# A change to a kernel

A Trainium2 kernel in raw Bass. Each change is traced through the code before it is run; then its result is given, and at the end why.

## The inputs

From the reference program:

~~~python
kernel_name = 'mk_cond_seq_d2_seqx_r2_79ede9'
~~~

The reference program's inputs, by name, type and shape:

~~~text
x: float32 [64, 128, 512]
cond_2048: float32 [64, 1024]
mask_BxSx1_fk1: float32 [64, 128, 1]
mask_BxS_ff1: float32 [64, 128]
L0_cond_ln_w: float32 [512]
L0_cond_ln_b: float32 [512]
L0_cond_Wq: float32 [512, 512]
L0_cond_bq: float32 [512]
L0_cond_Wk: float32 [512, 512]
L0_cond_bk: float32 [512]
L0_cond_Wv: float32 [512, 512]
L0_cond_bv: float32 [512]
L0_cond_W_emb: float32 [1024, 1024]
L0_cond_b_emb: float32 [1024]
L0_cond_ln2_w: float32 [512]
L0_cond_ln2_b: float32 [512]
L0_cond_W_out: float32 [512, 512]
L0_cond_b_out: float32 [512]
L1_cond_norm_w: float32 [512]
L1_cond_norm_b: float32 [512]
L1_cond_q_w: float32 [512, 512]
L1_cond_q_b: float32 [512]
L1_cond_k_w: float32 [512, 512]
L1_cond_k_b: float32 [512]
L1_cond_v_w: float32 [512, 512]
L1_cond_v_b: float32 [512]
L1_cond_emb_w: float32 [1024, 1024]
L1_cond_emb_b: float32 [1024]
L1_cond_sb_norm_w: float32 [512]
L1_cond_sb_norm_b: float32 [512]
L1_cond_out_w: float32 [512, 512]
L1_cond_out_b: float32 [512]
~~~

## The kernel

This version passes the check below. Parts that the changes do not touch are left out, as marked.

~~~python
from contextlib import ExitStack
from itertools import islice, zip_longest
import concourse.bass as bass
from concourse import mybir
F32 = mybir.dt.float32
F32R = mybir.dt.float32r
ALU = mybir.AluOpType
ACT = mybir.ActivationFunctionType
AX_X = mybir.AxisListType.X
P = 128
PAIR = 2
RING = 3
BIG = -1000000.0
EPS = 1e-5
def load_rows(sp, x, xr, pair, slot, arrived):
    sp.dma_start(xr[:, slot], x[bass.ds(pair * PAIR, PAIR)].rearrange("b t d -> t b d")).then_inc(arrived, 16)
def seq(per, pair, k):
    return pair * per + k
def f32(ap):
    return ap.bitcast(F32)
# ... lines 21 to 25 left out
def build(nc, T, out):
    x_d, cond_d = T["x"], T["cond_2048"]
    B, S, D = x_d.shape
    TE = cond_d.shape[1]
    NP = B // PAIR
    C = D // P
    H0, H1 = 8, 16
    HC = H1 // C
# ... lines 34 to 39 left out
    with root:
# ... lines 41 to 44 left out
        ps = [root.enter_context(nc.psum_tensor(f"bank{i}", [P, 512], F32)) for i in range(8)]
# ... lines 46 to 48 left out
        m.ident = sb("ident", [P, P])
# ... lines 50 to 64 left out
        m.xn = sb("xn", [P, PAIR, D])
        m.xT_hi = sb("xT_hi", [P, C, PAIR, P], F32R)
        m.xT_lo = sb("xT_lo", [P, C, PAIR, P], F32R)
# ... lines 68 to 87 left out
        m.rows = sb("rows", [P, D + RING * PAIR * P], F32R)
# ... lines 89 to 118 left out
        e = [{n: sem(f"l{l}_emb_{n}") for n in ("in0", "in1", "in2", "in3", "ps", "rows", "T_ps", "scale",
# ... lines 120 to 123 left out
        emb = [Embedding(nc, e[l], emb_w[l], m.cond_T, m.half_gain[:, l], m.half_shift[:, l], m.ident,
# ... lines 125 to 128 left out
        opening = first_steps(nc, m, s0, ps, T, sem, emb[0], x_d, x_in[0], mask_d, vec_rows, vcol, B, D, C, KE)
# ... lines 130 to 132 left out
def first_steps(nc, m, s, ps, T, sem, emb, x_d, x_in, mask_d, vec_rows, vcol, B, D, C, KE):
    Q, K, V, O = range(4)
# ... lines 135 to 147 left out
    half = C * D
# ... lines 149 to 155 left out
    X_BANKS = (6, 7)
# ... lines 157 to 180 left out
    def sync(sp):
        for dst, src in loads:
            sp.dma_start(dst, src).then_inc(small_in, 16)
# ... lines 184 to 190 left out
        for dst, src in loads2:
            sp.dma_start(dst, src).then_inc(small_in2, 16)
# ... lines 193 to 200 left out
    def gpsimd(pool):
        nc.gpsimd.memset(m.ident[:], 0.0).then_inc(made, 1)
# ... lines 203 to 229 left out
        for c in range(C):
            nc.gpsimd.tensor_tensor(m.w_lo[:, O, c, :], raw[O][:, c, :], f32(m.w_hi[:, O, c, :]),
                                    ALU.subtract).then_inc(s["out_lo"], 1)
        pool.wait_ge(s["out_lo"], C)
        yield
    def scalar(act):
        def high(n):
            act.wait_ge(raw_in[n], 16)
            if n == O:
                nc.scalar.activation(m.w_hi[:, n], raw[n], ACT.Copy).then_inc(s["split_hi"], C)
            else:
                for c in range(C):
                    nc.scalar.activation(m.w_hi[:, n, c, :], raw[n][:, c, :], ACT.Copy,
                                         scale=vcol("L0_cond_ln_w", c)).then_inc(s["split_hi"], 1)
        def part(k):
# ... lines 245 to 247 left out
            nc.scalar.activation(SPOTS[k], ps[PART_BANKS[k]][:, :], ACT.Copy).then_inc(part_out, 1)
        act.wait_ge(vec_ps, 1)
        nc.scalar.activation(m.vec[:, 0:2 * C], ps[4][:, 0:2 * C], ACT.Copy).then_inc(vec_ready, 1)
        act.wait_ge(mask_ps, 1)
        nc.scalar.activation(m.mask_col[:], ps[5][:, 0:2 * B].rearrange("p (l b) -> p l b", l=2),
                             ACT.Copy).then_inc(vec_ready, 1)
        act.wait_ge(mask_ps, 2)
        nc.scalar.activation(m.mask_off[:], ps[2][:, 0:B], ACT.Copy).then_inc(mask_off_ready, 1)
        act.wait_ge(mask_step, 6)
        act.wait_ge(made, ONES)
        for pair in range(2):
            for n, rows in enumerate((mask_hi, mask_lo)):
                r = 64 + 32 * n
                act.dma_start(f32(mask_rows[r:r + 1, pair, :]).rearrange("o (b t) -> o b t", b=PAIR),
                              f32(rows[pair * PAIR:(pair + 1) * PAIR, 0, :])).then_inc(s["masks_in"], 16)
        act.wait_ge(vec_ready, 2)
        high(K)
        for b in range(PAIR):
            act.wait_ge(s["xT_ps"], b + 1)
            nc.scalar.activation(m.xT_hi[:, :, b, :], ps[X_BANKS[b]][:, :].rearrange("p (c t) -> p c t", c=C),
                                 ACT.Copy).then_inc(s["xT_hi"], 1)
# ... lines 269 to 271 left out
        nc.scalar.activation(cond_tanh, cond, ACT.Tanh, scale=0.5).then_inc(tanh_ready, 1)
# ... lines 273 to 277 left out
        nc.scalar.activation(m.cond_T[:], ps[6][:, 0:KE * B].rearrange("p (k b) -> p k b", k=KE),
                             ACT.Copy, scale=0.5).then_inc(cond_ready, 1)
        act.wait_ge(vec_ps, 2)
        nc.scalar.activation(m.vec[:, 2 * C:n_vec], ps[7][:, 0:n_vec - 2 * C],
                             ACT.Copy).then_inc(vec_ready, 1)
        yield
    def vector(dve):
# ... lines 285 to 305 left out
        nc.vector.tensor_tensor(mask_lo, mask_in, f32(mask_hi), ALU.subtract).then_inc(mask_step, 1)
# ... lines 307 to 320 left out
        for b in range(PAIR):
            nc.vector.tensor_scalar(m.xn[:, b], m.xr[:, 0, b], m.mv[:, b, 0:1], m.rstd[:, b:b + 1], ALU.subtract,
                                    ALU.mult).then_inc(s["xn"], 1)
        low(K, range(C))
        for b in range(PAIR):
            dve.wait_ge(s["xT_hi"], b + 1)
            nc.vector.tensor_tensor(m.xT_lo[:, :, b, :], ps[X_BANKS[b]][:, :].rearrange("p (c t) -> p c t", c=C),
                                    f32(m.xT_hi[:, :, b, :]), ALU.subtract).then_inc(s["xT_lo"], 1)
# ... lines 329 to 334 left out
        nc.vector.tensor_tensor(key_bias[32:33, :], m.key_row, f32(key_bias[0:1, :]),
                                ALU.subtract).then_inc(s["key_bias"], 1)
# ... lines 337 to 348 left out
    def tensor(pe):
# ... lines 350 to 363 left out
        nc.tensor.transpose(ps[4][:, 0:2 * C], vec_in, m.ident[0:2 * C, 0:2 * C]).then_inc(vec_ps, 1)
# ... lines 365 to 368 left out
        nc.tensor.transpose(ps[2][:, 0:B], mask_in[:, 1, :], m.ident[0:B, 0:B]).then_inc(mask_ps, 1)
        for b in range(PAIR):
            pe.wait_ge(s["xn"], b + 1)
# ... lines 372 to 374 left out
            last.then_inc(s["xT_ps"], 1)
# ... lines 376 to 388 left out
        pe.wait_ge(s["xT_lo"], PAIR)
# ... lines 390 to 394 left out
        nc.tensor.transpose(ps[7][:, 0:rest], vec_in2, m.ident[0:rest, 0:rest]).then_inc(vec_ps, 1)
# ... lines 396 to 405 left out
class Embedding:
# ... lines 407 to 409 left out
        self.half_gain, self.half_shift, self.ident = half_gain, half_shift, ident
        self.bias, self.norm_gain, self.norm_shift = columns
        self.B, self.D, self.C, self.KE = B, D, C, KE
        self.wide = 2 * D // self.PARTS
    def room(self, parts, spare):
        B, C, D = self.B, self.C, self.D
        self.parts = [r.rearrange("p (k f) -> p k f", k=self.KE) for r in parts]
        self.rows = spare[:, 0:D]
# ... lines 418 to 423 left out
    def products(self, pe, bank):
        last = None
        for q in range(0, self.PARTS, 2):
            for t in range(2):
                pe.wait_ge(self.s[f"in{q + t}"], 16)
            at = q // 2 * self.wide
            for k in range(self.KE):
                for t in range(2):
                    last = self.nc.tensor.matmul(bank[self.B * t:self.B * t + self.B, at:at + self.wide],
                                                 self.cond_T[:, k, :], self.parts[q + t][:, k, :], start=(k == 0),
                                                 stop=(k == self.KE - 1), tile_position=(0, self.B * t))
                yield
        last.then_inc(self.s["ps"], 1)
    def copy_rows(self, dve, bank):
        dve.wait_ge(self.s["ps"], 1)
        self.nc.vector.tensor_copy(self.rows, bank[:, :]).then_inc(self.s["rows"], 1)
    def turned(self, pe, bank):
        pe.wait_ge(self.s["rows"], 1)
        for c in range(self.C):
            last = self.nc.tensor.transpose(bank[:, c * P:(c + 1) * P], self.rows[:, c * P:(c + 1) * P], self.ident[:])
        last.then_inc(self.s["T_ps"], 1)
    def leave_bank(self, dve, bank):
        nc, B, C = self.nc, self.B, self.C
        dve.wait_ge(self.s["T_ps"], 1)
        for c in range(C):
            at = (c % 2) * P + (c // 2) * B
            nc.vector.tensor_scalar(self.one_scale[:, c, :], bank[:, at:at + B], self.bias[c], 1.0, ALU.add, ALU.add)
            last = nc.vector.tensor_scalar(self.shift[:, c, :], bank[:, self.wide + at:self.wide + at + B],
                                           self.bias[C + c], None, ALU.add)
        last.then_inc(self.s["scale"], 1)
    def gains(self, dve):
        nc, C = self.nc, self.C
        dve.wait_ge(self.s["scale"], 1)
# ... lines 457 to 461 left out
        last.then_inc(self.s["scale"], 1)
        dve.wait_ge(self.s["scale"], 2)
        nc.vector.tensor_scalar(self.half_shift, self.shift, 0.5, None, ALU.mult).then_inc(self.s["done"], 1)
def project_rows(nc, w_hi, w_lo, m, a_hi, a_lo, b, bank, C):
    for c in range(C):
        yield nc.tensor.matmul(bank[:, :], a_hi[:, c, b, :], w_hi[:, m, c, :], start=(c == 0), stop=False)
        yield nc.tensor.matmul(bank[:, :], a_lo[:, c, b, :], w_hi[:, m, c, :], start=False, stop=False)
        yield nc.tensor.matmul(bank[:, :], a_hi[:, c, b, :], w_lo[:, m, c, :], start=False, stop=(c == C - 1))
def project_features(nc, w_hi, w_lo, m, f, a_hi, a_lo, dst, C, first, last=True):
    fs = slice(f * P, (f + 1) * P)
    for c in range(C):
# ... lines 473 to 478 stand in the diff
        pass
    return last
def several(n, steps):
    while list(islice(steps, n)):
        yield
def woven(one, other, n=None):
    for _ in islice(zip_longest(one, other), n):
        pass
def bodies(eng, NP, body, before=None):
# ... lines 488 to 498 left out
def layer0(nc, ctx, m, s, s1, ps, T, emb, opening, second, x_d, x1_d, x_in, mask_d, B, NP, D, C, H, DH):
    Q, K, V, O = range(4)
# ... lines 501 to 505 left out
    w_hi, w_lo, ident, bias_all, mask_col, xr = m.w_hi, m.w_lo, m.ident, m.bias_all, m.mask_col, m.xr
    half_gain, half_shift, eps, neg_half, seen = m.half_gain, m.half_shift, m.eps, m.neg_half, m.seen
    xn, xT_hi, xT_lo, stats, mv, ve, rstd = m.xn, m.xT_hi, m.xT_lo, m.stats, m.mv, m.ve, m.rstd
# ... lines 509 to 531 left out
    LAST_O_BANKS = (5, 7)
    block = ctx.enter_context(nc.Block())
    @block.sync
    def _(sp):
# ... lines 536 to 546 left out
        def body(i, first, more, last):
# ... lines 548 to 557 left out
            if first:
                sp.wait_ge(emb.s["ps"], 1)
# ... lines 560 to 571 left out
    def _(pool):
# ... lines 573 to 579 left out
        def end(prev):
            pool.wait_ge(s["y_var"], seq(1, prev, 1))
            inverse_root(0, mv_y, ve_y, rstd_y, s["y_var_eps"], s["y_rstd"], prev)
            pool.wait_ge(emb.s["done"], 1)
# ... lines 584 to 588 left out
        def low_parts(prev):
            for b in range(PAIR):
                pool.wait_ge(s["h_hi"], seq(PAIR, prev, b + 1))
                nc.gpsimd.tensor_tensor(h_lo[:, :, b, :], hs[:, b], f32(h_hi[:, :, b, :]),
                                        ALU.subtract).then_inc(s["h_lo"], 1)
        def residual(pair, slot):
            pool.wait_ge(s["xn"], seq(PAIR, pair, PAIR))
# ... lines 596 to 634 left out
    def _(dve):
# ... lines 636 to 639 left out
        def row_stats(pair, slot):
            dve.wait_ge(x_in, seq(16, pair, 16))
            for b in range(PAIR):
                nc.vector.bn_stats(stats[:, b], xr[:, slot, b]).then_inc(s["stats"], 1)
# ... lines 644 to 648 left out
        def norm(pair, slot):
            dve.wait_ge(s["rstd"], seq(1, pair, 1))
            for b in range(PAIR):
                nc.vector.tensor_scalar(xn[:, b], xr[:, slot, b], mv[:, b, 0:1], rstd[:, b:b + 1], ALU.subtract,
                                        ALU.mult).then_inc(s["xn"], 1)
        def x_low(pair, banks):
            for b in range(PAIR):
                dve.wait_ge(s["xT_hi"], seq(PAIR, pair, b + 1))
                nc.vector.tensor_tensor(xT_lo[:, :, b, :], banks[b][:, :].rearrange("p (c t) -> p c t", c=C),
                                        f32(xT_hi[:, :, b, :]), ALU.subtract).then_inc(s["xT_lo"], 1)
# ... lines 659 to 668 left out
        def end_add(prev, slot, b, bank):
            if isinstance(prev, int) and prev > 0 and b == 0:
                dve.wait_ge(stored, seq(16 * PAIR, prev - 1, 16 * PAIR))
            dve.wait_ge(s["o_ps"], seq(PAIR, prev, b + 1))
            dve.wait_ge(s["x_biased"], seq(1, prev, 1))
            nc.vector.tensor_tensor(x1[:, b], ps[bank][:, :], xr[:, slot, b], ALU.add).then_inc(s["x1"], 1)
# ... lines 675 to 680 left out
        def query_shift(i, b):
# ... lines 682 to 687 left out
            nc.vector.tensor_tensor(q3, q3, q_max[:, b].unsqueeze(2).broadcast_to([P, H, DH]),
                                    ALU.subtract).then_inc(s["q_less"], 1)
        def values(i, b):
            dve.wait_ge(s["v_bias"], seq(1, i, 1))
            dve.wait_ge(s["v_ps"], seq(PAIR, i, b + 1))
# ... lines 693 to 699 left out
        def weights_of(i):
            for b in range(PAIR):
# ... lines 702 to 705 left out
                for r in range(2):
                    rows = slice(DH * r, DH * r + DH)
# ... lines 708 to 710 left out
        def outputs(i):
            for b in range(PAIR):
                banks = ((4, 5), (6, 7))[b]
# ... lines 714 to 790 left out
    def _(act):
        def x_high(pair, banks):
            for b in range(PAIR):
                act.wait_ge(s["xT_ps"], seq(PAIR, pair, b + 1))
                nc.scalar.activation(xT_hi[:, :, b, :], banks[b][:, :].rearrange("p (c t) -> p c t", c=C),
                                     ACT.Copy).then_inc(s["xT_hi"], 1)
# ... lines 797 to 808 left out
        def gates(prev, some):
            act.wait_ge(s["gains"], seq(1, prev, 1))
            for b in some:
                act.wait_ge(s["z_ps"], seq(PAIR, prev, b + 1))
                for c in range(C):
                    last = nc.scalar.activation(g[:, b, c, :], ps[6 + b][:, c * P:(c + 1) * P], ACT.Identity,
                                                scale=gains[:, 0, c, b:b + 1], bias=gains[:, 1, c, b:b + 1])
# ... lines 816 to 820 left out
        def h_high(prev):
            for b in range(PAIR):
                act.wait_ge(s["silu"], seq(PAIR, prev, b + 1))
                nc.scalar.activation(h_hi[:, :, b, :], hs[:, b], ACT.Copy).then_inc(s["h_hi"], 1)
        def query_T(i):
            for b in range(PAIR):
                act.wait_ge(s["q_tr"], seq(PAIR, i, b + 1))
                nc.scalar.activation(qT[:, b], ps[(6, 4)[b]][:, :].rearrange("p (c t) -> p c t", c=C),
                                     ACT.Copy).then_inc(s["qT"], 1)
# ... lines 830 to 860 left out
    def _(pe):
# ... lines 862 to 865 left out
        def x_transposed(pair):
            for b in range(PAIR):
                pe.wait_ge(s["xn"], seq(PAIR, pair, b + 1))
                for c in range(C):
                    last = nc.tensor.transpose(ps[2 + b][:, c * P:(c + 1) * P], xn[:, b, c * P:(c + 1) * P], ident[:])
                last.then_inc(s["xT_ps"], 1)
        def z_transposed(prev):
            for b in range(PAIR):
                pe.wait_ge(s["z"], seq(PAIR, prev, b + 1))
                for c in range(C):
                    last = nc.tensor.transpose(ps[6 + b][:, c * P:(c + 1) * P], z[:, b, c * P:(c + 1) * P], ident[:])
                last.then_inc(s["z_ps"], 1)
        def out_rows(prev, b, bank):
            pe.wait_ge(s["h_lo"], seq(PAIR, prev, b + 1))
            done = None
            for done in project_rows(nc, w_hi, w_lo, O, h_hi, h_lo, b, ps[bank], C):
                yield
            done.then_inc(s["o_ps"], 1)
# ... lines 884 to 893 left out
        def body(i, first, more, last):
# ... lines 895 to 903 left out
            pe.wait_ge(s["xT_lo"], seq(PAIR, i, PAIR))
# ... lines 905 to 913 left out
            for f in range(C):
                if first and f % 2 == 0:
                    continue
                if f == 2:
                    pe.wait_ge(emb.s["scale"], 1)
# ... lines 919 to 926 left out
            for b in range(PAIR):
# ... lines 928 to 931 left out
                run(project_rows(nc, w_hi, w_lo, Q, xT_hi, xT_lo, b, ps[2 + b], C)).then_inc(s["q_ps"], 1)
            if first:
                next(start)
            for b in range(PAIR):
                run(project_rows(nc, w_hi, w_lo, V, xT_hi, xT_lo, b, ps[4 + b], C)).then_inc(s["v_ps"], 1)
# ... lines 937 to 950 left out
            for b in range(PAIR):
                if b == 1 and not last:
                    pe.wait_ge(s["xT_lo"], seq(PAIR, i + 1, PAIR))
                elif b == 1:
                    pe.wait_ge(s1["xT_lo"], PAIR)
                pe.wait_ge(s["k_rows"], seq(PAIR, i, b + 1))
                pe.wait_ge(s["qT"], seq(PAIR, i, b + 1))
                for c in range(C):
                    for r in range(2):
                        rows = slice(DH * r, DH * r + DH)
                        done = nc.tensor.matmul(ps[A_BANKS[b]][rows, c * DV:(c + 1) * DV], k_rows[:, b, c, rows],
                                                v[:, b, 2 * c + r, :], start=True, stop=True,
                                                tile_position=(0, DH * r))
# ... lines 964 to 967 left out
            for b in range(PAIR):
                banks = ((4, 5), (6, 7))[b]
                pe.wait_ge(s["att"], seq(PAIR, i, b + 1))
                for c in range(C):
                    done = nc.tensor.matmul(ps[banks[c // 2]][:, (c % 2) * DY:(c % 2 + 1) * DY], qT[:, b, c, :],
# ... lines 973 to 980 left out
        z_transposed(NP - 1)
        next(following)
        next(following)
        for b in range(PAIR):
            run(out_rows(NP - 1, b, LAST_O_BANKS[b]))
        emit(following)
def layer1(nc, m, s0, s, ps, T, emb, x1_d, out, x_in, mask_d, vec_rows, vcol, B, NP, D, C, HC, H, DH):
    Q, K, V, O = range(4)
    BV, BO = 3, 4
    w_hi, w_lo, ident, bias_all, mask_col, xr = m.w_hi, m.w_lo, m.ident, m.bias_all, m.mask_col, m.xr
    half_gain, half_shift, eps, neg_half, seen, qk_bias = \
        m.half_gain, m.half_shift, m.eps, m.neg_half, m.seen, m.qk_bias
    xn, xT_hi, xT_lo, stats, mv, ve, rstd = m.xn, m.xT_hi, m.xT_lo, m.stats, m.mv, m.ve, m.rstd
# ... lines 994 to 1000 left out
    prob = m.heads[:, 0:H * P].rearrange("p (a c t) -> p a c t", a=HC, c=C)
    prob_T = m.heads[:, H * P:2 * H * P].rearrange("p (a c t) -> p a c t", a=HC, c=C)
# ... lines 1003 to 1008 left out
    gains = sb("gains1", [P, 2, C, PAIR])
    half = [m.v1[:, n * D:(n + 1) * D] for n in range(2)]
    def slot_of(pair):
# ... lines 1012 to 1029 stand in the diff
                sp.dma_start(f32(mask_rows[DH * a:DH * a + 2, :]),
                             mask_d[1, :, bass.ds(pair * PAIR, PAIR)].rearrange("r b t -> r (b t)"))\
                    .then_inc(s["masks_in"], 16)
        def store(prev, b):
            sp.wait_ge(s["out"], seq(PAIR, prev, b + 1))
            sp.dma_start(out[prev * PAIR + b], y_out[:, b]).then_inc(s[f"stored{b}"], 16)
        def body(i, first, more, last):
# ... lines 1037 to 1044 left out
            if not last:
                sp.wait_ge(s["s_ps"], seq(PAIR * C, i, PAIR * C))
                sp.wait_ge(s["masks_in"], seq(16 * HC, i, 16 * HC))
# ... lines 1048 to 1055 left out
        emb.load(sp, (0, 1))
        sp.wait_ge(s0["silu"], PAIR * NP)
        emb.load(sp, (3,))
        sp.wait_ge(s["lo_vo"], 1)
        emb.load(sp, (2,))
# ... lines 1061 to 1066 left out
    def gpsimd(pool):
# ... lines 1068 to 1073 left out
        def gains_of(pair, first):
            if first:
                pool.wait_ge(emb.s["done"], 1)
# ... lines 1077 to 1085 left out
        def residual(pair, slot):
            pool.wait_ge(s["xn"], seq(PAIR, pair, PAIR))
# ... lines 1088 to 1099 left out
        def low(n):
            pool.wait_ge(s["hi"], (K, Q).index(n) + 1)
# ... lines 1102 to 1105 left out
        low(K)
# ... lines 1107 to 1133 left out
    def vector(dve):
        def row_stats(pair, slot):
            dve.wait_ge(x_in, seq(16, pair, 16))
            for b in range(PAIR):
                nc.vector.bn_stats(stats[:, b], xr[:, slot, b]).then_inc(s["stats"], 1)
# ... lines 1139 to 1141 left out
                last = nc.vector.bn_aggr(mv[:, b], stats[:, b])
            last.then_inc(s["var"], 1)
        def norm(pair, slot):
            dve.wait_ge(s["rstd"], seq(1, pair, 1))
# ... lines 1146 to 1155 stand in the diff
                if c % 2 == 0:
                    dve.wait_ge(s["qk_ps"], seq(C, pair, c // 2 + 1))
                at = (c % 2) * PAIR * P
                done = nc.vector.tensor_scalar(qk[:, K, c].rearrange("p b t -> p (b t)"),
                                               ps[banks[c // 2]][:, at:at + PAIR * P], qk_bias[:, K, c:c + 1],
# ... lines 1161 to 1163 left out
        def maxima(i, b, some):
            for a in some:
# ... lines 1166 to 1169 left out
        def prob_out(i, b, a, bank):
            dve.wait_ge(s["pT_ps"], seq(PAIR * C, i, b * C + a + 1))
            nc.vector.tensor_copy(prob_T[:, a], ps[bank][:, :].rearrange("p (c t) -> p c t", c=C))\
                .then_inc(s["pT"], 1)
        def gate(prev, b, bank):
            dve.wait_ge(s["gains"], seq(1, prev, 1))
            dve.wait_ge(s["z_ps"], seq(PAIR, prev, b + 1))
            for c in range(C):
# ... lines 1178 to 1184 stand in the diff
            dve.wait_ge(s["p_sum"], seq(PAIR, prev, b + 1))
            dve.wait_ge(s["y_ps"], seq(PAIR, prev, b + 1))
            last = nc.vector.tensor_tensor(
                z[:, b].rearrange("p (h d) -> p h d", h=H), ps[bank][:, :].rearrange("p (h d) -> p h d", h=H),
                p_sum[:, b, :].unsqueeze(2).broadcast_to([P, H, DH]), ALU.mult)
            last.then_inc(s["y"], 1)
            dve.wait_ge(s["y"], seq(PAIR, prev, b + 1))
            nc.vector.bn_stats(stats_y[:, b], z[:, b]).then_inc(s["y_stats"], 1)
            dve.wait_ge(s["y_stats"], seq(PAIR, prev, b + 1))
            nc.vector.tensor_copy(seen[:], eps[:, 0:1])
            nc.vector.bn_aggr(mv_y[:, b], stats_y[:, b]).then_inc(s["y_var"], 1)
        def values(i, b):
            dve.wait_ge(s["v_bias"], seq(1, i, 1))
            dve.wait_ge(s["v_ps"], seq(PAIR, i, b + 1))
# ... lines 1199 to 1202 left out
        def end_norm(prev, b):
            dve.wait_ge(s["y_rstd"], seq(PAIR, prev, b + 1))
            nc.vector.tensor_scalar(z[:, b], z[:, b], mv_y[:, b, 0:1], rstd_y[:, b:b + 1], ALU.subtract,
                                    ALU.mult).then_inc(s["z"], 1)
        def end_silu(prev, b):
            dve.wait_ge(s["tanh"], seq(PAIR, prev, b + 1))
            nc.vector.scalar_tensor_tensor(hs[:, b], th[:, b], 1.0, g[:, b], ALU.add, ALU.mult).then_inc(s["silu"], 1)
        def low_part(prev, b):
# ... lines 1211 to 1217 stand in the diff
            dve.wait_ge(s["x_biased"], seq(1, prev, 1))
            nc.vector.tensor_tensor(y_out[:, b], ps[bank][:, :], xr[:, slot, b], ALU.add).then_inc(s["out"], 1)
        def low(n):
            dve.wait_ge(s["hi"], (K, Q, V, O).index(n) + 1)
            for c in range(C):
                if n == O:
                    last = nc.vector.tensor_tensor(w_lo[:, n, c, :], m.raw[n][:, c, :], f32(w_hi[:, n, c, :]),
                                                   ALU.subtract)
                else:
                    last = nc.vector.scalar_tensor_tensor(w_lo[:, n, c, :], m.raw[n][:, c, :], weight_gain(c),
                                                          f32(w_hi[:, n, c, :]), ALU.mult, ALU.subtract)
            last.then_inc(s["lo_vo"], 1)
        def bias_sums():
            dve.wait_ge(s["rows_in"], 32)
            dve.wait_ge(s["sum_ps"], 1)
            for n, name in ((Q, "L1_cond_q_b"), (K, "L1_cond_k_b")):
# ... lines 1234 to 1237 left out
        def step0(i):
            maxima(i, 0, (0, 1, 2))
            end_outputs(i - 1, 1)
            maxima(i, 0, (3,))
            end_add(i - 1, slot_of(i - 1), 0)
# ... lines 1243 to 1247 left out
            x_low(i + 1, 0)
            x_low(i + 1, 1)
            end_add(i - 1, slot_of(i - 1), 1)
        def first_step0():
            maxima(0, 0, range(HC))
# ... lines 1253 to 1265 stand in the diff
                emb.gains(dve)
            else:
                end_norm(i, 0)
            keys_out(i + 1, (2, 3))
# ... lines 1270 to 1278 left out
        bias_sums()
        yield
        row_stats(0, slot_of(0))
        yield
# ... lines 1283 to 1289 stand in the diff
        keys_out(0, range(C))
        low(V)
        norm(1, slot_of(1))
        yield
# ... lines 1294 to 1305 left out
        end_outputs(LAST - 1, 1)
        maxima(LAST, 0, (3,))
        end_add(LAST - 1, slot_of(LAST - 1), 0)
# ... lines 1309 to 1312 left out
        prob_out(LAST, 0, 0, LAST_TURN_BANKS[0])
        maxima(LAST, 1, (2, 3))
        for a in (1, 2, 3):
            prob_out(LAST, 0, a, LAST_TURN_BANKS[a])
        values(LAST, 1)
        low_part(LAST - 1, 1)
        for a in (2, 3):
            prob_out(LAST, 1, a, a)
        for b in range(PAIR):
            end_outputs(LAST, b, LAST_Y_BANKS[b])
        for b in range(PAIR):
            end_norm(LAST, b)
        end_add(LAST - 1, slot_of(LAST - 1), 1, OTHER_O_BANK)
        gate(LAST, 1, LAST_Z_BANKS[1])
        for b in range(PAIR):
            end_silu(LAST, b)
        for b in range(PAIR):
            low_part(LAST, b)
# ... lines 1331 to 1339 stand in the diff
            for c in chunks:
                if c % 2 == 0:
                    act.wait_ge(s["qk_ps"], seq(C, pair, 2 + c // 2 + 1))
                at = (c % 2) * PAIR * P
                done = nc.scalar.activation(qk[:, Q, c].rearrange("p b t -> p (b t)"),
                                            ps[banks[c // 2]][:, at:at + PAIR * P], ACT.Identity,
# ... lines 1346 to 1348 left out
        def exps(i, b, some=range(HC), turned=False):
            for a in some:
                if turned:
                    act.wait_ge(s["pT_ps"], seq(PAIR * C, i, a + 1))
                act.wait_ge(s["top"], seq(PAIR * C, i, b * C + a + 1))
                for c in range(C):
                    h = C * a + c
                    last = nc.scalar.activation(prob[:, a, c, :], ps[a][:, c * P:(c + 1) * P], ACT.Exp,
                                                bias=top[:, b, h:h + 1], accum_out=total[:, b, h:h + 1])
                last.then_inc(s["prob"], 1)
# ... lines 1359 to 1367 stand in the diff
        def gate(prev, b, bank=Z_BANK):
            if b == 0:
                act.wait_ge(s["gains"], seq(1, prev, 1))
            act.wait_ge(s["z_ps"], seq(PAIR, prev, b + 1))
            for c in range(C):
                last = nc.scalar.activation(g[:, b, c, :], ps[bank][:, c * P:(c + 1) * P], ACT.Identity,
                                            scale=gains[:, 0, c, b:b + 1], bias=gains[:, 1, c, b:b + 1])
            last.then_inc(s["g"], 1)
        def tanh(prev, b):
            if isinstance(prev, int) and prev == LAST and b == 1:
# ... lines 1378 to 1381 left out
        def h_high(prev, b):
            act.wait_ge(s["silu"], seq(PAIR, prev, b + 1))
            nc.scalar.activation(h_hi[:, :, b, :], hs[:, b], ACT.Copy).then_inc(s["h_hi"], 1)
        def high(n):
            act.wait_ge(s[f"raw{n}"], 16)
            if n in (K, Q, O):
                last = nc.scalar.activation(w_hi[:, n], m.raw[n], ACT.Copy)
            else:
                for c in range(C):
                    last = nc.scalar.activation(w_hi[:, n, c, :], m.raw[n][:, c, :], ACT.Copy, scale=weight_gain(c))
            last.then_inc(s["hi"], 1)
        for k in range(2):
            act.wait_ge(s["part_ps"], k + 1)
            nc.scalar.activation(half[k], ps[2 + k][:, :], ACT.Copy).then_inc(s["part"], 1)
        for n in (K, Q):
            act.wait_ge(s[f"raw{n}"], 16)
            for c in range(C):
                last = nc.scalar.activation(m.raw[n][:, c, :], m.raw[n][:, c, :], ACT.Copy, scale=weight_gain(c))
# ... lines 1400 to 1403 left out
        high(K)
        yield
        act.wait_ge(s0["q_ps"], PAIR * NP)
# ... lines 1407 to 1413 stand in the diff
        queries_out(0, (0, 1))
        yield
        queries_out(0, (2, 3))
        def step0(i, first):
            if not first:
                copy_yT(i - 1, 1)
# ... lines 1420 to 1423 left out
            prob_out(i, 0, (0,))
            if not first:
                h_high(i - 1, 1)
            prob_out(i, 0, (1, 2, 3))
            x_high(i + 1, 0)
            x_high(i + 1, 1)
        def step1(i):
            copy_yT(i, 0)
# ... lines 1432 to 1435 left out
            prob_out(i, 1, (0,))
            h_high(i, 0)
            prob_out(i, 1, (1, 2, 3))
# ... lines 1439 to 1447 left out
        copy_yT(LAST - 1, 1)
        exps(LAST, 0)
        gate(LAST - 1, 1)
        tanh(LAST - 1, 1)
        exps(LAST, 1, (0,), True)
# ... lines 1453 to 1459 stand in the diff
            tanh(LAST, b)
# ... lines 1461 to 1477 stand in the diff
                yield
            done.then_inc(s["o_ps"], 1)
        def projected(pair, n, chunks):
            banks = qk_banks(pair, n)
            for f in chunks:
                dst = ps[banks[f // 2]][:, (f % 2) * PAIR * P:(f % 2 + 1) * PAIR * P]
                done = None
                for done in project_features(nc, w_hi, w_lo, n, f, xT_hi, xT_lo, dst, C, True):
                    yield
                if f % 2:
                    done.then_inc(s["qk_ps"], 1)
        def value_rows(i, b):
            done = None
            for done in project_rows(nc, w_hi, w_lo, V, xT_hi, xT_lo, b, ps[v_banks(i)[b]], C):
                yield
            done.then_inc(s["v_ps"], 1)
        def scores(i, b):
            if b == 0:
                pe.wait_ge(s["masks_in"], seq(16 * HC, i, 16 * HC))
                pe.wait_ge(s["q"], seq(2, i, 2))
                pe.wait_ge(s["k"], seq(2, i, 2))
            for a in range(HC):
                rows = slice(DH * a, DH * a + 2)
                nc.tensor.matmul(ps[a][:, :], one_rows[rows, :],
                                 mask_rows[rows, b * P:(b + 1) * P].unsqueeze(1).broadcast_to([2, C, P]),
                                 start=True, stop=False, tile_position=(DH * a, 0))
            for c in range(C):
                for a in range(HC):
                    rows = slice(DH * a, DH * a + DH)
                    last = nc.tensor.matmul(ps[a][:, c * P:(c + 1) * P], qk[rows, Q, c, b, :], qk[rows, K, c, b, :],
# ... lines 1508 to 1525 stand in the diff
                    last = nc.tensor.matmul(ps[bank][DH * a:DH * a + DH, c * P:(c + 1) * P],
# ... lines 1527 to 1533 stand in the diff
                if c == C - 1:
                    last.then_inc(s["y_ps"], 1)
                yield
        def norm_bias(c, wide):
            return vcol("L1_cond_norm_b", c).broadcast_to([P, wide])
        for k, n in enumerate((Q, K)):
            pe.wait_ge(s[f"raw{n}"], 16)
            for c in range(C):
                last = nc.tensor.matmul(ps[2 + k][32 * c:32 * c + 32, :], norm_bias(c, 32), m.raw[n][:, c, :],
                                        start=True, stop=True, tile_position=(0, 32 * c))
# ... lines 1544 to 1547 left out
        for k, n in enumerate((Q, K)):
            for f in range(C):
                nc.tensor.matmul(ps[3][:, n * C + f:n * C + f + 1], half[k][:, f * P:(f + 1) * P], chunk_of[:, 0:1],
                                 start=True, stop=True)
        pe.wait_ge(s[f"raw{V}"], 16)
        for c in range(C):
            last = nc.tensor.matmul(ps[2][:, :], norm_bias(c, P), m.raw[V][:, c, :], start=(c == 0), stop=(c == C - 1))
        last.then_inc(s["sum_ps"], 1)
        yield
# ... lines 1557 to 1563 stand in the diff
        pe.wait_ge(s["lo_qk"], 1)
        run(projected(0, K, range(C)))
        pe.wait_ge(s["lo_qk"], 2)
        run(projected(0, Q, (0, 1)))
        yield
        run(projected(0, Q, (2, 3)))
        pe.wait_ge(s["lo_vo"], 1)
        run(value_rows(0, 0))
        yield
        pe.wait_ge(s0["g"], PAIR * (NP - 1) + 1)
        run(value_rows(0, 1))
        yield
        def step0(i):
# ... lines 1577 to 1623 stand in the diff
        def last_pair():
# ... lines 1625 to 1653 stand in the diff
        first_step0()
        step1(0, True)
        pe.wait_ge(s["lo_vo"], 2)
        loop(pe, NP, body)
# ... lines 1658 to 1680 left out
~~~

## The check

Each version is built for the chip and then run in the instruction-level simulator with its race detector on. The run must end, and the outputs must be finite and agree with the reference within bounds. A version can fail by a data race, a semaphore race, a deadlock, NaN or inf, wrong values, a read of memory that it has not written, or a refusal by the build. The simulator fills memory that was never written with NaN and refuses most reads of bytes that still belong to an earlier tile. The race detector takes semaphore waits and drains, with what follows from them, as order. Queue order serves between TensorE's matmuls and transposes, except in the row-tile case below; on another engine it does not order a compute instruction's write after an earlier compute instruction's read, whatever the distance. It also counts as data races, when nothing orders them, two engines on one PSUM bank and 32-partition quadrant, reads included; two matmuls from different row tiles of one tiling mode into one bank and quadrant; and two Pool instructions in which different Q7 cores both read or both write the same 16 partitions, the cores being counted from each operand's start partition. A wait on an engine's compute instruction covers its earlier compute instructions. Most reads of SBUF or PSUM bytes last written under another tensor's name are refused, padding included.

## Change 1, to the kernel above

~~~diff
--- before.py
+++ after.py
@@ -473,6 +473,14 @@
         yield nc.tensor.matmul(dst, w_hi[:, m, c, fs], a_hi[:, c], start=(first and c == 0), stop=False)
         yield nc.tensor.matmul(dst, w_hi[:, m, c, fs], a_lo[:, c], start=False, stop=False)
         yield nc.tensor.matmul(dst, w_lo[:, m, c, fs], a_hi[:, c], start=False, stop=(last and c == C - 1))
+def turn_halves(nc, ident, banks, blocks):
+    half = P // 2
+    for n, src in enumerate(blocks):
+        for r in range(2):
+            rows = slice(half * r, half * r + half)
+            last = nc.tensor.transpose(banks[r][:, half * n:half * n + half], src[rows, :], ident[rows, rows],
+                                       tile_position=(half * r, 0))
+    return last
 def run(steps):
     last = None
     for last in steps:
@@ -1012,18 +1020,18 @@
         return (pair + NP) % RING
     def weight_gain(c):
         return vcol("L1_cond_norm_w", c)
-    Y_BANK, Z_BANK, O_BANK = 4, 7, 6
-    QK_BANKS, V_BANKS, X_BANKS = (5, 6), (5, 6), (5, 7)
+    Z_BANK, EMB_BANK = 4, 4
+    Y_BANKS, O_BANKS = (5, 7), (6, 4)
+    QK_BANKS, V_BANKS, X_BANKS = (7, 6), (5, 5), (7, 6)
+    HALF = P // 2
     FIRST_QK_BANKS, FIRST_V_BANKS = ((0, 1), (2, 3)), (4, 6)
     LAST = NP - 1
-    LAST_TURN_BANKS, LAST_V_BANKS = (4, 5, 7, 4), (5, 6)
-    LAST_Y_BANKS, LAST_Z_BANKS, LAST_O_BANKS, OTHER_O_BANK = (7, 6), (4, 0), (5, 1), 5
+    LAST_TURN_BANKS = (7, 6, 4, 7)
+    LAST_Y_BANKS, LAST_Z_BANKS, LAST_O_BANKS, OTHER_O_BANK = (4, 5), (7, 0), (6, 1), 6
     def qk_banks(pair, n):
         return FIRST_QK_BANKS[n] if isinstance(pair, int) and pair == 0 else QK_BANKS
     def v_banks(pair):
-        if isinstance(pair, int) and pair in (0, LAST):
-            return LAST_V_BANKS if pair else FIRST_V_BANKS
-        return V_BANKS
+        return FIRST_V_BANKS if isinstance(pair, int) and pair == 0 else V_BANKS
     def sync(sp):
         def load_masks(pair):
             for a in range(HC):
@@ -1146,10 +1154,15 @@
             for b in range(PAIR):
                 nc.vector.tensor_scalar(xn[:, b], xr[:, slot, b], mv[:, b, 0:1], rstd[:, b:b + 1], ALU.subtract,
                                         ALU.mult).then_inc(s["xn"], 1)
-        def x_low(pair, b, banks=X_BANKS):
-            dve.wait_ge(s["xT_hi"], seq(PAIR, pair, b + 1))
-            nc.vector.tensor_tensor(xT_lo[:, :, b, :], ps[banks[b]][:, :].rearrange("p (c t) -> p c t", c=C),
+        def first_x_low(b, bank):
+            dve.wait_ge(s["xT_hi"], b + 1)
+            nc.vector.tensor_tensor(xT_lo[:, :, b, :], ps[bank][:, :].rearrange("p (c t) -> p c t", c=C),
                                     f32(xT_hi[:, :, b, :]), ALU.subtract).then_inc(s["xT_lo"], 1)
+        def x_low(pair, r):
+            rows = slice(HALF * r, HALF * r + HALF)
+            dve.wait_ge(s["xT_hi"], seq(PAIR, pair, r + 1))
+            nc.vector.tensor_tensor(xT_lo[:, :, :, rows], ps[X_BANKS[r]][:, :].rearrange("p (c b t) -> p c b t", c=C, b=PAIR),
+                                    f32(xT_hi[:, :, :, rows]), ALU.subtract).then_inc(s["xT_lo"], 1)
         def keys_out(pair, chunks):
             banks = qk_banks(pair, K)
             for c in chunks:
@@ -1178,7 +1191,8 @@
                 last = nc.vector.tensor_scalar(g[:, b, c, :], ps[bank][:, c * P:(c + 1) * P], gains[:, 0, c, b:b + 1],
                                                gains[:, 1, c, b:b + 1], ALU.mult, ALU.add)
             last.then_inc(s["g_last"], 1)
-        def end_outputs(prev, b, bank=Y_BANK):
+        def end_outputs(prev, b, bank=None):
+            bank = Y_BANKS[b] if bank is None else bank
             dve.wait_ge(s["prob"], seq(PAIR * C, prev, C * (b + 1)))
             nc.vector.reciprocal(p_sum[:, b, :].rearrange("p (c a) -> p c a", c=C),
                                  total[:, b, :].rearrange("p (a c) -> p c a", a=HC)).then_inc(s["p_sum"], 1)
@@ -1211,7 +1225,8 @@
             dve.wait_ge(s["h_hi"], seq(PAIR, prev, b + 1))
             nc.vector.tensor_tensor(h_lo[:, :, b, :], hs[:, b], f32(h_hi[:, :, b, :]),
                                     ALU.subtract).then_inc(s["h_lo"], 1)
-        def end_add(prev, slot, b, bank=O_BANK):
+        def end_add(prev, slot, b, bank=None):
+            bank = O_BANKS[b] if bank is None else bank
             if not (isinstance(prev, int) and prev == 0):
                 dve.wait_ge(s[f"stored{b}"], seq(16, prev, 0))
             dve.wait_ge(s["o_ps"], seq(PAIR, prev, b + 1))
@@ -1253,13 +1268,13 @@
             low(O)
             x_low(1, 0)
             x_low(1, 1)
-            emb.copy_rows(dve, ps[O_BANK])
+            emb.copy_rows(dve, ps[EMB_BANK])
         def step1(i, first, more):
             maxima(i, 1, (0, 1, 2))
             end_outputs(i, 0)
             maxima(i, 1, (3,))
             if first:
-                emb.leave_bank(dve, ps[Z_BANK])
+                emb.leave_bank(dve, ps[EMB_BANK])
                 end_norm(i, 0)
             keys_out(i + 1, (0, 1))
             if first:
@@ -1283,7 +1298,7 @@
         norm(0, slot_of(0))
         yield
         for b in range(PAIR):
-            x_low(0, b, (2, 3))
+            first_x_low(b, 2 + b)
         yield
         row_stats(1, slot_of(1))
         yield
@@ -1331,9 +1346,14 @@
         for b in range(PAIR):
             end_add(LAST, slot_of(LAST), b, LAST_O_BANKS[b])
     def scalar(act):
-        def x_high(pair, b, banks=X_BANKS):
-            act.wait_ge(s["xT_ps"], seq(PAIR, pair, b + 1))
-            nc.scalar.activation(xT_hi[:, :, b, :], ps[banks[b]][:, :].rearrange("p (c t) -> p c t", c=C),
+        def first_x_high(b, bank):
+            act.wait_ge(s["xT_ps"], b + 1)
+            nc.scalar.activation(xT_hi[:, :, b, :], ps[bank][:, :].rearrange("p (c t) -> p c t", c=C),
+                                 ACT.Copy).then_inc(s["xT_hi"], 1)
+        def x_high(pair, r):
+            act.wait_ge(s["xT_ps"], seq(PAIR, pair, PAIR))
+            nc.scalar.activation(xT_hi[:, :, :, HALF * r:HALF * r + HALF],
+                                 ps[X_BANKS[r]][:, :].rearrange("p (c b t) -> p c b t", c=C, b=PAIR),
                                  ACT.Copy).then_inc(s["xT_hi"], 1)
         def queries_out(pair, chunks):
             banks = qk_banks(pair, Q)
@@ -1359,9 +1379,17 @@
         def prob_out(i, b, some):
             for a in some:
                 act.wait_ge(s["pT_ps"], seq(PAIR * C, i, b * C + a + 1))
+                first, r = a // 2 * 2, a % 2
+                nc.scalar.activation(prob_T[:, first:first + 2, :, HALF * r:HALF * r + HALF],
+                                     ps[a][:, :].rearrange("p (n c t) -> p n c t", n=2, c=C),
+                                     ACT.Copy).then_inc(s["pT"], 1)
+        def last_prob_out(some):
+            for a in some:
+                act.wait_ge(s["pT_ps"], seq(PAIR * C, LAST, C + a + 1))
                 nc.scalar.activation(prob_T[:, a], ps[a][:, :].rearrange("p (c t) -> p c t", c=C),
                                      ACT.Copy).then_inc(s["pT"], 1)
-        def copy_yT(prev, b, bank=Y_BANK):
+        def copy_yT(prev, b, bank=None):
+            bank = Y_BANKS[b] if bank is None else bank
             act.wait_ge(s["yT_ps"], seq(PAIR, prev, b + 1))
             nc.scalar.activation(yT[:], ps[bank][:, :].rearrange("p (c t) -> p c t", c=C),
                                  ACT.Copy).then_inc(s["yT"], 1)
@@ -1407,7 +1435,7 @@
         high(Q)
         yield
         for b in range(PAIR):
-            x_high(0, b, (2, 3))
+            first_x_high(b, 2 + b)
         yield
         act.wait_ge(s0["v_ps"], PAIR * NP)
         high(V)
@@ -1453,7 +1481,7 @@
         h_high(LAST - 1, 1)
         exps(LAST, 1, (1, 2, 3), True)
         copy_yT(LAST, 0, LAST_Y_BANKS[0])
-        prob_out(LAST, 1, (0, 1))
+        last_prob_out((0, 1))
         copy_yT(LAST, 1, LAST_Y_BANKS[1])
         gate(LAST, 0, LAST_Z_BANKS[0])
         for b in range(PAIR):
@@ -1461,17 +1489,25 @@
         for b in range(PAIR):
             h_high(LAST, b)
     def tensor(pe):
-        def x_transposed(pair, b, banks=X_BANKS):
-            pe.wait_ge(s["xn"], seq(PAIR, pair, b + 1))
+        def first_x_turned(b, bank):
+            pe.wait_ge(s["xn"], b + 1)
             for c in range(C):
-                last = nc.tensor.transpose(ps[banks[b]][:, c * P:(c + 1) * P], xn[:, b, c * P:(c + 1) * P], ident[:])
+                last = nc.tensor.transpose(ps[bank][:, c * P:(c + 1) * P], xn[:, b, c * P:(c + 1) * P], ident[:])
             last.then_inc(s["xT_ps"], 1)
+        def x_turned():
+            banks = [ps[n] for n in X_BANKS]
+            turn_halves(nc, ident, banks, [xn[:, b, c * P:(c + 1) * P] for c in range(C) for b in range(PAIR)])\
+                .then_inc(s["xT_ps"], PAIR)
         def z_transposed(prev, b, bank=Z_BANK):
             pe.wait_ge(s["z"], seq(PAIR, prev, b + 1))
+            last = None
             for c in range(C):
                 last = nc.tensor.transpose(ps[bank][:, c * P:(c + 1) * P], z[:, b, c * P:(c + 1) * P], ident[:])
-            last.then_inc(s["z_ps"], 1)
-        def out_rows(prev, b, bank=O_BANK):
+                if c == C - 1:
+                    last.then_inc(s["z_ps"], 1)
+                yield
+        def out_rows(prev, b, bank=None):
+            bank = O_BANKS[b] if bank is None else bank
             pe.wait_ge(s["h_lo"], seq(PAIR, prev, b + 1))
             done = None
             for done in project_rows(nc, w_hi, w_lo, O, h_hi, h_lo, b, ps[bank], C):
@@ -1508,18 +1544,18 @@
                                             start=False, stop=(c == C - 1), tile_position=(DH * a, 0))
                     if c == C - 1:
                         last.then_inc(s["s_ps"], 1)
-        def prob_turned(i, b, some, banks=range(HC)):
+        def last_prob_turned(b, some, banks=range(HC)):
             for a in some:
-                pe.wait_ge(s["prob"], seq(PAIR * C, i, b * C + a + 1))
+                pe.wait_ge(s["prob"], seq(PAIR * C, LAST, b * C + a + 1))
                 for c in range(C):
                     last = nc.tensor.transpose(ps[banks[a]][:, c * P:(c + 1) * P], prob[:, a, c, :], ident[:])
                 last.then_inc(s["pT_ps"], 1)
-        def mixed(i, b, first, bank=Y_BANK):
-            pe.wait_ge(s["v"], seq(PAIR, i, b + 1))
-            if b == 1 and bank == Y_BANK:
-                pe.wait_ge(s["y"], seq(PAIR, i, 1))
-            elif b == 0 and not first:
-                pe.wait_ge(s["y"], seq(PAIR, i - 1, PAIR))
+        def prob_turned():
+            for a in (0, 2):
+                turn_halves(nc, ident, (ps[a], ps[a + 1]), [prob[:, a + n, c, :] for n in range(2) for c in range(C)])\
+                    .then_inc(s["pT_ps"], 2)
+        def mixed(i, b, bank):
+            pe.wait_ge(s["v"], seq(PAIR, i, PAIR))
             pe.wait_ge(s["pT"], seq(PAIR * C, i, C * (b + 1)))
             for c in range(C):
                 for a in range(HC):
@@ -1527,7 +1563,8 @@
                                             v[:, b, HC * c + a, :], prob_T[:, a, c, :], start=True, stop=True,
                                             tile_position=(0, DH * a))
             last.then_inc(s["yT_ps"], 1)
-        def turned(prev, b, bank=Y_BANK):
+        def turned(prev, b, bank=None):
+            bank = Y_BANKS[b] if bank is None else bank
             pe.wait_ge(s["yT"], seq(PAIR, prev, b + 1))
             for c in range(C):
                 last = nc.tensor.transpose(ps[bank][:, c * P:(c + 1) * P], yT[:, c, :], ident[:])
@@ -1557,7 +1594,7 @@
         pe.wait_ge(s["bias"], 1)
         yield
         for b in range(PAIR):
-            x_transposed(0, b, (2, 3))
+            first_x_turned(b, 2 + b)
         yield
         pe.wait_ge(s["xT_lo"], PAIR)
         pe.wait_ge(s["bias"], 1)
@@ -1577,47 +1614,52 @@
             scores(i, 0)
             woven(out_rows(i - 1, 0), turned(i - 1, 1))
             run(value_rows(i, 0))
-            z_transposed(i - 1, 1)
-            prob_turned(i, 0, (0, 1))
+            z_turned = z_transposed(i - 1, 1)
+            run(islice(z_turned, C - 1))
+            pe.wait_ge(s["prob"], seq(PAIR * C, i, C))
+            pe.wait_ge(s["xn"], seq(PAIR, i + 1, PAIR))
+            pe.wait_ge(s["y"], seq(PAIR, i - 1, PAIR))
             pe.wait_ge(s["out"], seq(PAIR, i - 1, 1))
+            run(z_turned)
+            prob_turned()
+            x_turned()
+            pe.wait_ge(s["v"], seq(PAIR, i, 1))
             run(value_rows(i, 1))
-            prob_turned(i, 0, (2, 3))
-            pe.wait_ge(s["v"], seq(PAIR, i, 1))
-            x_transposed(i + 1, 0)
             pe.wait_ge(s["g"], seq(PAIR, i - 1, PAIR))
-            x_transposed(i + 1, 1)
-            pe.wait_ge(s["v"], seq(PAIR, i, PAIR))
             run(out_rows(i - 1, 1))
-            mixed(i, 0, False)
+            mixed(i, 0, Y_BANKS[0])
         def first_step0():
             scores(0, 0)
             pe.wait_ge(s0["x1"], PAIR * NP)
-            x_transposed(1, 0)
-            x_transposed(1, 1)
             pe.wait_ge(s["v"], PAIR)
-            products = emb.products(pe, ps[O_BANK])
+            pe.wait_ge(s["xn"], 2 * PAIR)
+            x_turned()
+            products = emb.products(pe, ps[EMB_BANK])
             run(islice(products, 3 * emb.KE // 2))
-            prob_turned(0, 0, range(HC))
+            pe.wait_ge(s["prob"], C)
+            prob_turned()
             run(products)
-            mixed(0, 0, True)
+            mixed(0, 0, Y_BANKS[0])
         def step1(i, first):
             scores(i, 1)
             pe.wait_ge(s["xT_lo"], seq(PAIR, i + 1, PAIR))
             if first:
-                emb.turned(pe, ps[Z_BANK])
+                emb.turned(pe, ps[EMB_BANK])
             woven(projected(i + 1, K, (0, 1)), turned(i, 0))
-            if not first:
+            run(projected(i + 1, K, (2, 3)))
+            if first:
+                pe.wait_ge(emb.s["scale"], 1)
+            else:
                 pe.wait_ge(s["out"], seq(PAIR, i - 1, PAIR))
-            run(projected(i + 1, K, (2, 3)))
-            if first:
-                pe.wait_ge(emb.s["scale"], 1)
-            z_transposed(i, 0)
+            run(z_transposed(i, 0))
+            pe.wait_ge(s["prob"], seq(PAIR * C, i, PAIR * C))
             pe.wait_ge(s["k"], seq(2, i + 1, 1))
             run(projected(i + 1, Q, (0, 1)))
-            prob_turned(i, 1, range(HC))
+            prob_turned()
             pe.wait_ge(s["k"], seq(2, i + 1, 2))
             run(projected(i + 1, Q, (2, 3)))
-            mixed(i, 1, first)
+            pe.wait_ge(s["q"], seq(2, i + 1, 1))
+            mixed(i, 1, Y_BANKS[1])
         def body(i, first, more, last):
             step0(i)
             step1(i, False)
@@ -1625,29 +1667,29 @@
             scores(LAST, 0)
             woven(out_rows(LAST - 1, 0), turned(LAST - 1, 1))
             run(value_rows(LAST, 0))
-            z_transposed(LAST - 1, 1)
+            run(z_transposed(LAST - 1, 1))
             pe.wait_ge(s["prob"], seq(PAIR * C, LAST, C))
             scores(LAST, 1)
             pe.wait_ge(s["y"], seq(PAIR, LAST - 1, PAIR))
-            prob_turned(LAST, 0, (0,), LAST_TURN_BANKS)
+            last_prob_turned(0, (0,), LAST_TURN_BANKS)
+            pe.wait_ge(s["out"], seq(PAIR, LAST - 1, 1))
+            last_prob_turned(0, (1,), LAST_TURN_BANKS)
             pe.wait_ge(s["v"], seq(PAIR, LAST, 1))
-            prob_turned(LAST, 0, (1,), LAST_TURN_BANKS)
-            pe.wait_ge(s["out"], seq(PAIR, LAST - 1, 1))
             run(value_rows(LAST, 1))
             pe.wait_ge(s["g"], seq(PAIR, LAST - 1, PAIR))
-            prob_turned(LAST, 0, (2,), LAST_TURN_BANKS)
+            last_prob_turned(0, (2,), LAST_TURN_BANKS)
             pe.wait_ge(s["pT"], seq(PAIR * C, LAST, 1))
-            prob_turned(LAST, 0, (3,), LAST_TURN_BANKS)
-            mixed(LAST, 0, False, LAST_Y_BANKS[0])
-            prob_turned(LAST, 1, range(HC))
+            last_prob_turned(0, (3,), LAST_TURN_BANKS)
+            mixed(LAST, 0, LAST_Y_BANKS[0])
+            last_prob_turned(1, range(HC))
             outputs = out_rows(LAST - 1, 1, OTHER_O_BANK)
             run(islice(outputs, 2))
             woven(turned(LAST, 0, LAST_Y_BANKS[0]), islice(outputs, C))
-            mixed(LAST, 1, False, LAST_Y_BANKS[1])
+            mixed(LAST, 1, LAST_Y_BANKS[1])
             run(islice(outputs, 3))
             woven(turned(LAST, 1, LAST_Y_BANKS[1]), outputs)
             for b in range(PAIR):
-                z_transposed(LAST, b, LAST_Z_BANKS[b])
+                run(z_transposed(LAST, b, LAST_Z_BANKS[b]))
             pe.wait_ge(s["out"], seq(PAIR, LAST - 1, PAIR))
             for b in range(PAIR):
                 run(out_rows(LAST, b, LAST_O_BANKS[b]))
~~~

### Trace

1. The diff, in order.
- `turn_halves`: 64-row transposes, tile rows 0 and 64, going to `banks[0]` and `banks[1]`.
- Bank table: Z and embedding 4, Y (5,7), O (6,4), QK (7,6), V (5,5), X (7,6), plus new last-pair banks.
- DVE: `first_x_low`; `x_low` by query half; per-b defaults in `end_outputs` and `end_add`; embedding on bank 4.
- ACT: `first_x_high`, `x_high` by half, `prob_out` by half, `last_prob_out`, `copy_yT` defaults.
- PE: `first_x_turned`, `x_turned` (`xT_ps` +2), `z_transposed` as a generator, `prob_turned` (`pT_ps` +2 twice), and `mixed` waiting for both `v`.
- PE order: `step0`, `first_step0`, `step1` and `last_pair` rearranged.

2. Is `turn_halves` legal, and are its shapes right? With r=1, source and identity start at partition 64 and `tile_position=(64, 0)` matches. Each output is [128, 64], and eight blocks fill 512 fp32, one bank. Row tile 0 writes only `banks[0]` and row tile 1 only `banks[1]`, so the two row tiles never share a bank here.

3. Do the readers unpack it correctly? X blocks run c outer, b inner, and `"p (c b t)"` matches. Prob blocks run n, c. `prob_out` takes a=3 as first=2, r=1 and writes `prob_T[:, 2:4, :, 64:128]`. Both layouts agree, with three free dims.

4. Do the counts work? `pT_ps` gains 2+2 = 4 per b, and ACT waits at 8i+1 to 8i+4 for b=0, each met by the batch containing its bank. `xT_ps` gains 2 per pair, and `x_high` waits 2(i+1)+2. `pT` still gains 4 per b, so `mixed` drains all four banks before the next `scores` uses 32-row tiles there.

5. Banks, middle pair i=1, `step0`.
- `out_rows(0,0)` to 6: `scores` waited `q` = 4, so queries have left.
- `turned(0,1)` to 7: `yT` is waited.
- `value_rows(1,0)` to 5: the earlier Z wait follows DVE's read of Y bank 5.
- Z to 4: `h_lo` follows gate 0.
- `x_turned` to 7 and 6: the `y` and `out` waits cover both readers.
- `value_rows(1,1)` to 5: `v` = 3 is waited.
- `out_rows(0,1)` to 4: `g` is waited.
- `mixed` to 5: `v` = 4 is waited.
PSUM ownership closes in this step.

6. Banks, `step1`. K goes to 7 and 6 after `xT_lo` for both halves. Z goes to 4 after `out` or `emb.s["scale"]`. Q goes to 7 and 6 after `k` counts 1 and 2. `mixed(i,1)` goes to 7 after `q` count 1. In the first pair, `v` = 2 clears banks 4 and 6, and `s0["x1"]` clears 7. Each reuse has a named wait.

7. Does holding back the last Z transpose deadlock? It now waits for `prob` = 8i+4, `xn`, `y` and `out`. The `y` and `out` producers need `y_ps` and `o_ps`, both already issued. ACT's order of `exps(i,0)` against `gate(i-1,1)` and the place of `norm(i+1)` are left out. The last pair prints `exps(LAST, 0)` before `gate(LAST - 1, 1)`, and no printed line shows a cycle.

8. Embedding: `products` writes 4 after `v`, `copy_rows` reads 4, `emb.turned` waits for `rows`, and `leave_bank` finishes before the `scale` wait that precedes Z. That chain is ordered.

9. SBUF reuse of `xT_hi` in `step0`. The old order was `run(value_rows(i, 1))` and then `x_transposed(i + 1, 0)`. The new order is `x_turned()`, `pe.wait_ge(s["v"], seq(PAIR, i, 1))`, `run(value_rows(i, 1))`. `value_rows(i,1)` reads `a_hi[:, c, b, :]`, which is pair i's `xT_hi[:, c, 1, :]`. Can ACT overwrite it for pair i+1 first?

10. For i=1, `x_turned` raises `xT_ps` to 6. ACT's `x_high(2, 0)` has the single wait `act.wait_ge(s["xT_ps"], seq(PAIR, pair, PAIR))`, which is 6. It writes `xT_hi[:, :, :, 0:64]`, both sequences. The wait covers PE work up to `x_turned`, and `value_rows(1,1)` comes after it. Formerly the same wait covered that projection, so the move loses the write-after-read edge.

11. Does another ACT wait restore it? Before `x_high`, ACT runs `prob_out(i, 0, (0,))`, `h_high(i - 1, 1)` and `prob_out(i, 0, (1, 2, 3))`. The `prob_out` waits name `pT_ps`, raised before `x_turned`. `h_high` waits for `silu` of (i-1, 1) from DVE. That would cover the projection only if DVE ran `values(i,1)`, which waits for `v_ps` of b=1, before `end_silu(i-1,1)`. The loop's DVE lines between `end_add(i - 1, ..., 0)` and `x_low` are left out. In the last pair, `values(LAST, 1)` is printed immediately before `low_part(LAST - 1, 1)`, and the matching `end_silu` can only lie earlier. If the loop has that order too, nothing covers the read.

12. What of `xT_lo`? `x_low(i+1,0)` waits only for `xT_hi`. If `values(i,1)` precedes it on DVE, its `v_ps` wait protects `xT_lo`. That says nothing for ACT's earlier write of `xT_hi`. The PE's own `v` = 2i+1 wait delays the projection further after `xT_ps` has risen, widening the window.

13. Last pair: there is no `x_turned`. Turn banks 7, 6, 4, 7 are preceded by `y`, `out`, `g` and `pT` waits, and `mixed` to 4 follows all `pT`. These places close.

14. Weighing: PSUM banks, counts and layouts hold. The exposed access is ACT's `x_high(i+1, 0)` write of `xT_hi` against PE's later `value_rows(i, 1)` read. Its only direct wait precedes that read, and the detector judges by order whatever the timing. An unseen DVE order could rescue it, but the printed last pair suggests otherwise. The forecast is a data race in SBUF in the first trip of the loop's `step0`.

Verdict before the run: it fails with a data race (chance of passing: 30 in 100).

### Result

The version failed with a data race.

~~~text
RaceCondition: Single-core race (core 0)
WRITE(xT_hi) without proper synchronization with prior op READ(xT_hi) which is PE instruction #6367, but this WRITE is only synchronized with PE instructions through #6364.
Prior Instruction I-3948 :  PE Matmult out=[dt.float32@bank5_set:[[512, 128], [1, 512]]] in=[dt.float32r@w_lo_set+4096:[[8192, 128], [1, 512]], dt.float32r@xT_hi_set+128:[[1024, 128], [1, 128]]] start_tensor_calc=False stop_tensor_calc=False tile_size=(128, 128) tile_position=(0, 0) 
Current Instruction I-2142 : ACT Activation wait:S[l1_xT_ps]>=R[Activation_tmp_2139] out=[dt.float32r@xT_hi_set:[[1024, 128], [128, 8], [1, 64]]] in=[dt.float32@bank7_set:[[512, 128], [1, 512]], 0, 1, 0] func=ActivationFunctionType.Copy  update:S[l1_xT_hi]++1
~~~

## Trying a fix

Steps 9 to 11 found this: ACT I-2142, in `x_high`, writes `xT_hi` covered through PE #6364, while #6367, I-3948 on bank5, still reads it for `value_rows(i, 1)`. ACT needs that projection's `v_ps` count; waiting there leaves the grouped half transposes as changed.

~~~diff
--- before.py
+++ after.py
@@ -1352,4 +1352,6 @@
                                  ACT.Copy).then_inc(s["xT_hi"], 1)
         def x_high(pair, r):
+            if r == 0:
+                act.wait_ge(s["v_ps"], seq(PAIR, pair, 0))
             act.wait_ge(s["xT_ps"], seq(PAIR, pair, PAIR))
             nc.scalar.activation(xT_hi[:, :, :, HALF * r:HALF * r + HALF],
~~~

For pair i+1 the count is 2(i+1), reached at the end of `value_rows(i, 1)`, so all its reads precede the writes. `x_low` follows through `xT_hi`, which protects `xT_lo` too. The old `xT_ps` wait already implied this dependency, so a new cycle is unlikely. A fault in later loop trips or the last pair, hidden until now, is the main risk. Chance of passing: 84 in 100.

The patched version passed the check.

The run confirms that the `v_ps` wait removes the reported race and that the version ends with values within bounds; it was not run on a chip. The patch cures the fault. Each half writes both sequences, so the order is needed. `x_low` waits for `xT_hi`, so `xT_lo` needs no patch. The grouped half transposes stay.

## Why change 1 failed

The deciding rule comes from the check: a wait on an engine's compute instruction covers that engine's earlier compute instructions, not its later ones. Before the change `run(value_rows(i, 1))` stood ahead of `x_transposed(i + 1, 0)`, so the wait for `xT_ps` covered the projection's reads.

A chip is exposed too: the Trainium skill's architecture overview says engines run in parallel and unsynchronized access to one memory is a real hazard. No run on hardware shows wrong values there.

The trace in hindsight. The forecast was right, and by the real cause. Steps 9 and 10 decided it, and both hold.

Step 11 inferred the loop's DVE order from the printed last pair, since those lines are left out; the reported race settles that no hidden wait covered the read. Step 7 rested on left-out ACT lines; the patched version keeps every PE wait named there and ends, which settles that doubt. The trace named no second fault. Its closing of banks, counts and half layouts agrees with the passing run.

To carry over. When a producer's signalling instruction is moved ahead of a read on the same engine, check whether another engine took that signal as leave to overwrite the operand, and look for a wait, direct or through another engine, on that read or on a later compute instruction of its engine.
